# A change to a kernel

A Trainium2 kernel in Tile. Each change is traced through the code before it is run; then its result is given, and at the end why.

## The inputs

From the reference program:

~~~python
kernel_name = 'mk_adj_preln_d2_adj_512_5e125e'
~~~

The reference program's inputs, by name, type and shape:

~~~text
x: float32 [128, 128, 512]
adj: float32 [128, 128, 128]
L0_gnn_W1: float32 [1024, 512]
L0_gnn_b1: float32 [1024]
L0_gnn_gamma: float32 [1024]
L0_gnn_beta: float32 [1024]
L0_gnn_W2: float32 [512, 1024]
L0_gnn_b2: float32 [512]
L1_gnn_W: float32 [512, 1024]
~~~

## The kernel

This version passes the check below.

~~~python
from contextlib import ExitStack
import concourse.bass as bass
import concourse.tile as tile
from concourse import mybir
from concourse._compat import with_exitstack
FP = mybir.dt.float32
AF = mybir.ActivationFunctionType
ALU = mybir.AluOpType
AX = mybir.AxisListType
PSUM = bass.MemoryType.PSUM
DRAM = bass.MemoryType.DRAM
EPS_LN = 1e-5
EPS_DEG = 1e-6
TINY = 1.1754943508222875e-38
@with_exitstack
def gnn_kernel(
    ctx: ExitStack,
    tc: tile.TileContext,
    x: bass.AP,
    adj: bass.AP,
    w1t: bass.AP,
    b1: bass.AP,
    gamma: bass.AP,
    beta: bass.AP,
    w2t: bass.AP,
    b2: bass.AP,
    wt: bass.AP,
    out: bass.AP,
):
    nc = tc.nc
    N, C, D = x.shape
    DH = w1t.shape[1]
    P = 128
    B = 32
    Q = P // B
    KD, KH = D // P, DH // P
    NP = N // 2
    assert C == P and D == 512 and DH == 2 * D and N % 2 == 0
    ADD, SUB, MUL, MAX = ALU.add, ALU.subtract, ALU.mult, ALU.max
    const = ctx.enter_context(tc.tile_pool(name="const", bufs=1))
    pool = ctx.enter_context(tc.tile_pool(name="pool", bufs=2))
    dram = ctx.enter_context(tc.tile_pool(name="dram", bufs=3, space=DRAM))
    psum = ctx.enter_context(tc.tile_pool(name="psum", bufs=6, space=PSUM))
    def bank(name):
        return psum.tile([P, 512], FP, tag="w", name=name)
    def small_bank(name):
        return psum.tile([P, 512], FP, tag="n", name=name, bufs=2)
    X, ADJ, ADJB = {}, {}, {}
    def load_blocks(dst, src):
        for j in range(Q):
            nc.sync.dma_start(
                out=dst[B * j : B * (j + 1)].rearrange("b g (i a) -> b g i a", a=B),
                in_=src.rearrange("g (i b) (j a) -> j b g i a", b=B, a=B)[j],
            )
    def load(p):
        pair = slice(2 * p, 2 * p + 2)
        X[p] = pool.tile([P, 2, D], FP, tag="x", name="x_t", bufs=4)
        ADJB[p] = pool.tile([P, 2, P], FP, tag="adjb", name="adjb")
        ADJ[p] = pool.tile([P, 2, P], FP, tag="adj", name="adj_t")
        nc.sync.dma_start(out=X[p], in_=x[pair].rearrange("g c d -> c g d"))
        load_blocks(ADJB[p], adj[pair])
        nc.sync.dma_start(out=ADJ[p], in_=adj[pair].rearrange("g c e -> c g e"))
    b1_bc = const.tile([P, DH], FP, name="b1_bc")
    b2_bc = const.tile([P, D], FP, name="b2_bc")
    gb = const.tile([P, 2, KH], FP, name="gb")
    eps = const.tile([P, 1], FP, name="eps")
    nc.vector.memset(eps, EPS_LN)
    def operands(tag, k, n):
        return {m: const.tile([P, k, n], FP, name=tag + m)
                for m in ("b11", "b21", "b22", "t1", "t2", "t3", "t4")}
    w1, w2, w3 = operands("w1", 2, 512), operands("w2", 4, 256), operands("w3", 2, 512)
    BLOCKS = (("b11", 0, 0), ("b21", 1, 0), ("t3", 0, 1), ("b22", 1, 1))
    def load_w1():
        for m, rows, cols in BLOCKS:
            nc.scalar.dma_start(
                out=w1[m],
                in_=w1t[256 * rows : 256 * rows + 256, 512 * cols : 512 * cols + 512]
                .rearrange("(k p) h -> p k h", p=P))
    def load_small():
        for jj in range(Q):
            for i, v in enumerate((beta, gamma)):
                nc.sync.dma_start(
                    out=gb[B * jj : B * (jj + 1), i].rearrange("a (l h) -> a l h", h=2),
                    in_=v.rearrange("(l a) (j h) -> j a l h", a=B, j=Q)[jj])
        nc.sync.dma_start(out=b2_bc, in_=b2.partition_broadcast(P))
    def vector_of(i, k):
        c = 2 * (k % 4) + k // 4
        return gb[:, i, c : c + 1]
    def load_w2():
        for jj in range(Q):
            src = w2t.rearrange("(j k a) o -> j a k o", j=Q, a=B)[jj]
            for m, rows, cols in BLOCKS:
                nc.sync.dma_start(
                    out=w2[m][B * jj : B * (jj + 1)],
                    in_=src[:, 4 * rows : 4 * rows + 4, 256 * cols : 256 * cols + 256])
    def load_w3():
        for jj in range(Q):
            src = wt.rearrange("(n j k a) o -> j a n k o", n=2, j=Q, a=B)[jj]
            for m, rows, cols in BLOCKS:
                nc.gpsimd.dma_start(out=w3[m][B * jj : B * (jj + 1)],
                                    in_=src[:, cols, 2 * rows : 2 * rows + 2, :])
    def weight_sums(w, eng):
        eng.tensor_tensor(w["t1"], w["t3"], w["b11"], SUB)
        nc.gpsimd.tensor_tensor(w["t3"], w["b22"], w["t3"], SUB)
        eng.tensor_tensor(w["t2"], w["b22"], w["t1"], SUB)
        eng.tensor_tensor(w["t4"], w["b21"], w["t2"], SUB)
    c0 = const.tile([P, D], FP, name="c0")
    def beta_products():
        pc = bank("pc")
        for k in range(KH):
            betas = pool.tile([P, P], FP, tag="betas", name="betas")
            nc.vector.tensor_copy(betas, vector_of(0, k).to_broadcast([P, P]))
            for cols, ms in enumerate((("b11", "b21"), ("t3", "b22"))):
                nc.tensor.matmul(pc[:, 256 * cols : 256 * cols + 256], betas,
                                 w2[ms[k // 4]][:, k % 4, :], start=(k == 0 and cols == 0),
                                 stop=(k == KH - 1), skip_group_check=True)
        nc.vector.tensor_copy(c0, pc)
    def scale_w2(m, rows):
        for k in range(4):
            nc.scalar.activation(w2[m][:, k, :], w2[m][:, k, :], AF.Copy,
                                 scale=vector_of(1, 4 * rows + k))
    def ln_stats(src, mv, tag):
        width = src.shape[-1]
        st = pool.tile([P, width // 512, 6], FP, tag=tag + "st", name="st")
        for i in range(width // 512):
            nc.vector.bn_stats(st[:, i, :], src[:, i * 512 : (i + 1) * 512])
        nc.vector.bn_aggr(mv, st.rearrange("p i s -> p (i s)"))
    def ln_scale(mv, tag):
        sd = pool.tile([P, 2], FP, tag=tag + "sd", name="sd")
        nc.scalar.activation(sd, mv[:, :, 1], AF.Sqrt, bias=eps)
        rs = pool.tile([P, 2, 2], FP, tag=tag + "rs", name="rs")
        nc.vector.reciprocal(rs[:, 0, :], sd)
        nc.vector.scalar_tensor_tensor(rs[:, 1, :], mv[:, :, 0], -1.0, rs[:, 0, :], MUL, MUL)
        return rs
    def seven(w, left, kk, n, hooks, fill):
        A, Bb, Cc = bank("pA"), bank("pB"), bank("pC")
        A, Bb, Cc = A[:, :n], Bb[:, :n], Cc[:, :n]
        def product(dst, lhs, rhs, first):
            for k in range(kk):
                nc.tensor.matmul(dst, left[lhs](k), w[rhs][:, k, :], start=(first and k == 0),
                                 stop=(k == kk - 1), skip_group_check=True)
        for name, dst, lhs, rhs, first in (
            ("p1", A, "a11", "b11", True),
            ("p2", Bb, "a12", "b21", True),
            ("p6", A, "s2", "t2", False),
            ("p5", Cc, "s1", "t1", True),
            ("p7", A, "s3", "t3", False),
            ("fill", None, None, None, None),
            ("p4", A, "a22", "t4", False),
            ("p3", Cc, "s4", "b22", False),
        ):
            if dst is None:
                for f in fill:
                    f()
            else:
                product(dst, lhs, rhs, first)
            if hooks["bg"]:
                for f in hooks["bg"].pop(0):
                    f()
            if name in hooks:
                hooks[name](A, Bb, Cc)
    MV, RS = {}, {}
    HT, ANT, SB, S, DN = ({} for _ in range(5))
    H0, L1, R, NT, L2, G, X1, H3, H3T, L3, GB, OP, PZ, PS = ({} for _ in range(14))
    def stats(p, kind, g):
        if (kind, p) not in MV:
            MV[kind, p] = pool.tile([P, 2, 2], FP, tag=f"mv{kind}", name="mv")
        src = R[p][g] if kind == 2 else (X if kind == 1 else X1)[p][:, g, :]
        ln_stats(src, MV[kind, p][:, g, :], f"l{kind}")
    def scales(p, kind):
        RS[kind, p] = ln_scale(MV.pop((kind, p)), f"l{kind}")
    def prep_adj(p):
        a = ADJ.pop(p)
        deg = pool.tile([P, 2], FP, tag="deg", name="deg")
        nc.vector.tensor_reduce(deg, a, AX.X, ADD)
        nc.vector.tensor_scalar(deg, deg, EPS_DEG, None, MAX)
        nc.vector.reciprocal(deg, deg)
        nc.vector.tensor_tensor(a, a, deg.unsqueeze(2).to_broadcast([P, 2, P]), MUL)
        d = dram.tile([2, P, P], FP, tag="and", name="an_scratch")
        nc.sync.dma_start(out=d.rearrange("g c e -> c g e"), in_=a)
        anb = pool.tile([P, 2, P], FP, tag="anb", name="anb", bufs=1)
        load_blocks(anb, d)
        ANT[p] = anb
    def prep_incidence(p, part):
        if part == 0:
            at = pool.tile([P, 2, P], FP, tag="ht", name="adjt", bufs=1)
            nc.vector.transpose(at.rearrange("p g c -> p (g c)"),
                                ADJB.pop(p).rearrange("p g c -> p (g c)"))
            SB[p] = pool.tile([P, 2, P + 1], FP, tag="sb", name="sb", bufs=1)
            nc.vector.tensor_copy(SB[p][:, :, P : P + 1], at[:, :, 0:1])
            nc.vector.tensor_scalar(at, at, 0.0, None, ALU.not_equal)
            HT[p] = at
            return
        cnt = pool.tile([P, 2], FP, tag="cnt", name="cnt")
        nc.vector.tensor_reduce(cnt, HT[p], AX.X, ADD)
        nc.vector.tensor_scalar(cnt, cnt, 1.0, None, MAX)
        nc.vector.reciprocal(cnt, cnt)
        nc.vector.tensor_tensor(SB[p][:, :, :P], HT[p], cnt.unsqueeze(2).to_broadcast([P, 2, P]), MUL)
    def prep_norm(p, g):
        rs = RS[1, p]
        if p not in H0:
            H0[p] = pool.tile([P, 2, D], FP, tag="h0", name="h0", bufs=1)
        nc.scalar.activation(H0[p][:, g, :], X[p][:, g, :], AF.Relu,
                             bias=rs[:, 1, g : g + 1], scale=rs[:, 0, g : g + 1])
    def residual(p, g):
        nc.gpsimd.tensor_tensor(X[p][:, g, :], X[p][:, g, :], H0[p][:, g, :], ADD)
        nc.gpsimd.tensor_tensor(X[p][:, g, :], X[p][:, g, :], b2_bc, ADD)
    def prep_ant(p):
        anb = ANT[p]
        ANT[p] = pool.tile([P, 2, P], FP, tag="ant", name="ant", bufs=4)
        nc.vector.transpose(ANT[p].rearrange("p g c -> p (g c)"), anb.rearrange("p g c -> p (g c)"))
    def node_matrix(p):
        ps = small_bank("ps_s")
        sb, ht = SB.pop(p), HT.pop(p)
        for g in range(2):
            nc.tensor.matmul(ps[:, g * 256 : g * 256 + P + 1], ht[:, g, :], sb[:, g, :],
                             start=True, stop=True)
        v = ps.rearrange("p (g c) -> p g c", g=2)
        S[p] = pool.tile([P, 2, P], FP, tag="s", name="s", bufs=3)
        nc.scalar.activation(S[p], v[:, :, :P], AF.Copy)
        inv = pool.tile([P, 2], FP, tag="inv", name="inv")
        nc.vector.tensor_scalar(inv, v[:, :, P], TINY, None, MAX)
        nc.vector.reciprocal(inv, inv)
        DN[p] = pool.tile([P, 2], FP, tag="dinv", name="dinv", bufs=4)
        nc.vector.scalar_tensor_tensor(DN[p], v[:, :, P], 0.0, inv, ALU.is_gt, MUL)
    def left_tiles(tag, names, k):
        return {m: pool.tile([P, k, P], FP, tag=tag + m, name=tag + m, bufs=1) for m in names}
    def chunked(tiles):
        return {m: (lambda k, t=t: t[:, k, :]) for m, t in tiles.items()}
    def conv1_nodes(p):
        h = H0[p]
        pz = []
        for g in range(2):
            z = small_bank("pz")
            for k in range(KD):
                nc.tensor.matmul(z[:, k * P : (k + 1) * P], h[:, g, k * P : (k + 1) * P],
                                 S[p][:, g, :], start=True, stop=True)
            pz.append(z.rearrange("p (k c) -> p k c", k=KD))
        PZ[p] = pz
    def conv1_left(p):
        pz = PZ.pop(p)
        l = left_tiles("z", ("a11", "a12", "a22", "s1", "s2", "s3", "s4"), 2)
        nc.scalar.activation(l["a11"], pz[0][:, :2], AF.Copy)
        nc.scalar.activation(l["a22"], pz[1][:, 2:], AF.Copy)
        nc.scalar.activation(l["a12"], pz[0][:, 2:], AF.Copy)
        nc.vector.tensor_tensor(l["s1"], pz[1][:, :2], l["a22"], ADD)
        nc.vector.tensor_tensor(l["s3"], l["a11"], pz[1][:, :2], SUB)
        nc.gpsimd.tensor_tensor(l["s2"], l["s1"], l["a11"], SUB)
        nc.gpsimd.tensor_tensor(l["s4"], l["a12"], l["s2"], SUB)
        L1[p] = chunked(l)
    def conv1_weights(p, bg, fill):
        dn = DN[p]
        ra, rb = (pool.tile([P, DH], FP, tag="r", name="r", bufs=3) for _ in range(2))
        R[p] = [ra, rb]
        lo, hi = slice(0, 512), slice(512, 1024)
        da, db = dn[:, 0:1], dn[:, 1:2]
        stt = nc.vector.scalar_tensor_tensor
        def p7(A, Bb, Cc):
            nc.scalar.activation(rb[:, hi], A, AF.Copy, scale=db)
            stt(rb[:, hi], Cc, db, rb[:, hi], MUL, ADD)
            nc.gpsimd.tensor_tensor(rb[:, hi], rb[:, hi], b1_bc[:, hi], ADD)
        def p3(A, Bb, Cc):
            stt(ra[:, hi], Cc, da, ra[:, hi], MUL, ADD)
            for h in (lo, hi):
                nc.gpsimd.tensor_tensor(ra[:, h], ra[:, h], b1_bc[:, h], ADD)
        seven(w1, L1.pop(p), 2, 512, {
            "bg": bg,
            "p1": lambda A, Bb, Cc: nc.scalar.activation(ra[:, lo], A, AF.Copy, scale=da),
            "p2": lambda A, Bb, Cc: stt(ra[:, lo], Bb, da, ra[:, lo], MUL, ADD),
            "p6": lambda A, Bb, Cc: nc.scalar.activation(ra[:, hi], A, AF.Copy, scale=da),
            "p7": p7,
            "p4": lambda A, Bb, Cc: stt(rb[:, lo], A, db, b1_bc[:, lo], MUL, ADD),
            "p3": p3,
        }, fill)
    def inner_relu(p, g):
        nc.scalar.activation(R[p][g], R[p][g], AF.Relu)
    def inner_norm(p, g):
        rs = RS[2, p]
        nc.scalar.activation(R[p][g], R[p][g], AF.Identity, bias=rs[:, 1, g : g + 1],
                             scale=rs[:, 0, g : g + 1])
    def inner_transpose(p, g):
        t = pool.tile([P, Q, B, KH], FP, tag="bt", name="bt", bufs=1)
        nc.vector.transpose(t.rearrange("p j b k -> p j k b"),
                            R[p][g].rearrange("p (j k b) -> p j k b", j=Q, k=KH))
        d = dram.tile([P, DH], FP, tag="nd", name="n_scratch")
        nc.sync.dma_start(out=d, in_=t.rearrange("p j b k -> p (j b k)"))
        nt = pool.tile([P, P, KH], FP, tag="nt", name="nt")
        for jj in range(Q):
            nc.sync.dma_start(
                out=nt[B * jj : B * (jj + 1)].rearrange("a (i b) k -> a i (b k)", b=B),
                in_=d.rearrange("(i a) (j e) -> j a i e", a=B, j=Q)[jj])
        NT[p, g] = nt
    def conv2_left(p, *names):
        if p not in L2:
            L2[p] = {m: pool.tile([P, 4, P], FP, tag="n" + m, name="n" + m, bufs=1)
                     for m in ("a11", "a12", "a22", "s1", "s2", "s3", "s4")}
        l = L2[p]
        na, nb = (NT[p, g].rearrange("p c k -> p k c") if (p, g) in NT else None for g in range(2))
        tt, copy = nc.vector.tensor_tensor, nc.scalar.activation
        for m in names:
            if m == "a11":
                copy(l[m], na[:, :4], AF.Copy)
            elif m == "a12":
                copy(l[m], na[:, 4:], AF.Copy)
            elif m == "a22":
                copy(l[m], nb[:, 4:], AF.Copy)
            elif m == "s1":
                tt(l[m], nb[:, :4], nb[:, 4:], ADD)
            elif m == "s2":
                tt(l[m], l["s1"], l["a11"], SUB)
            elif m == "s3":
                tt(l[m], na[:, :4], nb[:, :4], SUB)
            elif m == "s4":
                nc.gpsimd.tensor_tensor(l[m], l["a12"], l["s2"], SUB)
    def conv2_weights(p, bg, fill):
        G[p] = g = pool.tile([P, 2, D], FP, tag="g", name="g", bufs=1)
        lo, hi = slice(0, 256), slice(256, 512)
        tt, copy = nc.vector.tensor_tensor, nc.scalar.activation
        def p7(A, Bb, Cc):
            copy(g[:, 1, hi], A, AF.Copy)
            tt(g[:, 1, hi], Cc, g[:, 1, hi], ADD)
            nc.gpsimd.tensor_tensor(g[:, 1, hi], g[:, 1, hi], c0[:, hi], ADD)
        def p3(A, Bb, Cc):
            tt(g[:, 0, hi], Cc, g[:, 0, hi], ADD)
            nc.gpsimd.tensor_tensor(g[:, 0, :], g[:, 0, :], c0, ADD)
        seven(w2, chunked(L2.pop(p)), 4, 256, {
            "bg": bg,
            "p1": lambda A, Bb, Cc: copy(g[:, 0, lo], A, AF.Copy),
            "p2": lambda A, Bb, Cc: tt(g[:, 0, lo], Bb, g[:, 0, lo], ADD),
            "p6": lambda A, Bb, Cc: copy(g[:, 0, hi], A, AF.Copy),
            "p7": p7,
            "p4": lambda A, Bb, Cc: tt(g[:, 1, lo], A, c0[:, lo], ADD),
            "p3": p3,
        }, fill)
    def conv2_nodes(p):
        g, s = G.pop(p), S.pop(p)
        for i in (1, 0):
            py = small_bank("py")
            nc.tensor.matmul(py, s[:, i, :], g[:, i, :], start=True, stop=True)
            PS[p, i] = py
    def conv2_out(p, g):
        if p not in X1:
            X1[p] = pool.tile([P, 2, D], FP, tag="x1", name="x1")
        nc.vector.scalar_tensor_tensor(X1[p][:, g, :], PS.pop((p, g)), DN[p][:, g : g + 1],
                                       X[p][:, g, :], MUL, ADD)
    def layer1_norm(p, g):
        rs = RS[3, p]
        if p not in H3:
            H3[p] = pool.tile([P, 2, D], FP, tag="h3", name="h3", bufs=1)
        nc.scalar.activation(H3[p][:, g, :], X1[p][:, g, :], AF.Relu,
                             bias=rs[:, 1, g : g + 1], scale=rs[:, 0, g : g + 1])
    def layer1_transpose(p, g):
        t = pool.tile([P, Q, B, KD], FP, tag="hbt", name="hbt")
        nc.vector.transpose(t.rearrange("p j b k -> p j k b"),
                            H3[p][:, g, :].rearrange("p (j k b) -> p j k b", j=Q, k=KD))
        d = dram.tile([P, D], FP, tag="hd", name="h_scratch")
        nc.sync.dma_start(out=d, in_=t.rearrange("p j b k -> p (j b k)"))
        if p not in H3T:
            H3T[p] = pool.tile([P, 2, P, KD], FP, tag="h3t", name="h3t", bufs=1)
        for jj in range(Q):
            nc.sync.dma_start(
                out=H3T[p][B * jj : B * (jj + 1), g].rearrange("a (i b) k -> a i (b k)", b=B),
                in_=d.rearrange("(i a) (j e) -> j a i e", a=B, j=Q)[jj])
    def layer1_left(p):
        t = H3T.pop(p)
        na, nb = (t[:, g].rearrange("p c k -> p k c") for g in range(2))
        l = left_tiles("h", ("s1", "s2", "s3", "s4"), 2)
        nc.vector.tensor_tensor(l["s1"], nb[:, :2], nb[:, 2:], ADD)
        nc.vector.tensor_tensor(l["s3"], na[:, :2], nb[:, :2], SUB)
        nc.gpsimd.tensor_tensor(l["s2"], l["s1"], na[:, :2], SUB)
        nc.gpsimd.tensor_tensor(l["s4"], na[:, 2:], l["s2"], SUB)
        L3[p] = chunked(l) | {
            "a11": lambda k: t[:, 0, :, k],
            "a12": lambda k: t[:, 0, :, 2 + k],
            "a22": lambda k: t[:, 1, :, 2 + k],
        }
    def layer1_weights(p, bg, fill):
        GB[p] = gb_t = pool.tile([P, 2, D], FP, tag="gb", name="gb_t", bufs=1)
        o = pool.tile([P, D], FP, tag="oa", name="oa", bufs=1)
        tt, copy = nc.vector.tensor_tensor, nc.scalar.activation
        def p7(A, Bb, Cc):
            copy(gb_t[:, 1, :], A, AF.Copy)
            tt(gb_t[:, 1, :], Cc, gb_t[:, 1, :], ADD)
        def p3(A, Bb, Cc):
            tt(gb_t[:, 0, :], Cc, gb_t[:, 0, :], ADD)
            OP[p] = A, Bb, o
        seven(w3, L3.pop(p), 2, 512, {
            "bg": bg,
            "p1": lambda A, Bb, Cc: copy(o, A, AF.Copy),
            "p6": lambda A, Bb, Cc: copy(gb_t[:, 0, :], A, AF.Copy),
            "p7": p7,
            "p3": p3,
        }, fill)
    def aggregate(p):
        A, Bb, o = OP[p]
        g, an = GB.pop(p), ANT.pop(p)
        nc.tensor.matmul(A, an[:, 1, :], g[:, 1, :], start=False, stop=True, skip_group_check=True)
        nc.tensor.matmul(Bb, an[:, 0, :], g[:, 0, :], start=False, stop=True, skip_group_check=True)
    def finish(p):
        A, Bb, o = OP.pop(p)
        x1 = X1[p]
        nc.vector.scalar_tensor_tensor(x1[:, 1, :], A, 0.0, x1[:, 1, :], MAX, ADD)
        nc.vector.tensor_tensor(o, Bb, o, ADD)
        nc.vector.scalar_tensor_tensor(x1[:, 0, :], o, 0.0, x1[:, 0, :], MAX, ADD)
        nc.sync.dma_start(out=out[2 * p : 2 * p + 2].rearrange("g c d -> c g d"), in_=x1)
    def at(p, f, *a):
        return [lambda: f(p, *a)] if 0 <= p < NP else []
    def run(stage, p, bg, fill):
        if 0 <= p < NP:
            stage(p, bg, fill)
            return
        for i, fs in enumerate(bg):
            for f in (fill if i == 5 else []) + fs:
                f()
    def first(t):
        run(conv1_weights, t, [
            at(t + 2, load) + at(t - 2, stats, 3, 1) + at(t - 1, conv2_left, "a11")
            + at(t - 2, stats, 3, 0),
            at(t - 2, scales, 3) + at(t - 1, conv2_left, "a12", "s3"),
            at(t - 2, layer1_norm, 1) + at(t - 1, conv2_left, "s2", "s4"),
            at(t - 2, layer1_norm, 0) + at(t - 2, layer1_transpose, 1),
            at(t - 2, layer1_transpose, 0),
            [],
            at(t - 3, finish),
            at(t - 1, conv2_left, "a22") + at(t + 1, prep_ant),
        ], at(t - 3, aggregate) + at(t + 1, node_matrix))
    def second(t, adj_of=None):
        run(conv2_weights, t - 1, [
            at(t, inner_relu, 1) + at(t + 2 if adj_of is None else adj_of, prep_adj),
            at(t, stats, 2, 1),
            at(t, inner_relu, 0) + at(t - 2, layer1_left),
            at(t + 1, prep_norm, 0) + at(t, stats, 2, 0),
            at(t, scales, 2) + at(t + 1, prep_norm, 1),
            at(t, inner_norm, 1) + at(t + 2, prep_incidence, 0),
            at(t + 1, conv1_left),
            at(t, inner_norm, 0) + at(t, inner_transpose, 1),
        ], at(t + 1, conv1_nodes))
    def third(t):
        run(layer1_weights, t - 2, [
            at(t + 2, prep_incidence, 1) + at(t + 1, residual, 1),
            at(t, inner_transpose, 0) + at(t + 1, residual, 0),
            at(t + 2, stats, 1, 0),
            at(t + 2, stats, 1, 1),
            at(t + 2, scales, 1),
            [],
            at(t - 1, conv2_out, 1) + at(t - 1, conv2_out, 0),
            at(t, conv2_left, "s1"),
        ], at(t - 1, conv2_nodes))
    def head():
        load_w1()
        load(0)
        nc.sync.dma_start(out=b1_bc, in_=b1.partition_broadcast(P))
        load(1)
        load_w2()
        load_small()
        for g in range(2):
            stats(0, 1, g)
        scales(0, 1)
        prep_incidence(0, 0)
        prep_incidence(0, 1)
        for g in range(2):
            prep_norm(0, g)
        node_matrix(0)
        conv1_nodes(0)
        weight_sums(w1, nc.vector)
        conv1_left(0)
        conv1_weights(0, [
            at(0, residual, 1) + at(0, residual, 0) + at(1, prep_incidence, 0),
            at(1, prep_incidence, 1),
            at(1, stats, 1, 0),
            at(1, stats, 1, 1) + at(1, scales, 1),
            at(0, prep_adj) + at(2, load),
            at(1, prep_norm, 1),
            at(1, prep_norm, 0),
            [],
        ], at(1, node_matrix))
        conv1_nodes(1)
        conv1_left(1)
        inner_relu(0, 1)
        stats(0, 2, 1)
        inner_relu(0, 0)
        stats(0, 2, 0)
        scales(0, 2)
        beta_products()
        for g in (1, 0):
            inner_norm(0, g)
            inner_transpose(0, g)
        conv1_weights(1, [
            [lambda: scale_w2("b11", 0)] + at(0, prep_ant),
            at(2, prep_incidence, 0) + at(2, prep_incidence, 1) + at(1, prep_adj) + at(3, load),
            [lambda: scale_w2("t3", 0)] + at(2, stats, 1, 0),
            at(2, stats, 1, 1) + at(2, scales, 1),
            [lambda: scale_w2("b22", 1)] + at(1, residual, 1) + at(1, residual, 0),
            [lambda: scale_w2("b21", 1)],
            [lambda: weight_sums(w2, nc.vector)],
            at(1, prep_ant),
        ], at(2, node_matrix))
        conv2_left(0, "a11", "a12", "s1", "s3", "s2", "s4", "a22")
        second(1, 2)
        load_w3()
        weight_sums(w3, nc.gpsimd)
        prep_ant(2)
        prep_adj(3)
        third(1)
    def tail(t):
        p = t - 1
        conv2_nodes(p)
        run(layer1_weights, t - 2, [
            [],
            at(p, conv2_out, 1) + at(p, conv2_out, 0) + at(p, stats, 3, 1) + at(p, stats, 3, 0),
            at(p, scales, 3),
            at(p, layer1_norm, 1) + at(p, layer1_norm, 0),
            at(p, layer1_transpose, 1) + at(p, layer1_transpose, 0),
            [],
            [],
            [],
        ], [])
        aggregate(t - 2)
        layer1_left(p)
        finish(t - 2)
        layer1_weights(p, [[]] * 8, [])
        aggregate(p)
        finish(p)
    with tc.manual_schedule():
        head()
        for t in range(2, NP):
            first(t)
            second(t)
            third(t)
        first(NP)
        second(NP)
        tail(NP)
_OUT = ((128, 128, 512), "float32")
def kernel(x, adj, L0_gnn_W1, L0_gnn_b1, L0_gnn_gamma, L0_gnn_beta, L0_gnn_W2, L0_gnn_b2, L1_gnn_W):
    import numpy as np
    import concourse.bacc as bacc
    from concourse.bass_utils import run_bass_kernel_spmd
    given = {
        "x": np.asarray(x),
        "adj": np.asarray(adj),
        "w1t": np.asarray(L0_gnn_W1).T,
        "b1": np.asarray(L0_gnn_b1),
        "gamma": np.asarray(L0_gnn_gamma).reshape(-1, 128).T,
        "beta": np.asarray(L0_gnn_beta).reshape(-1, 128).T,
        "w2t": np.asarray(L0_gnn_W2).T,
        "b2": np.asarray(L0_gnn_b2),
        "wt": np.asarray(L1_gnn_W).T,
    }
    nc = bacc.Bacc("TRN2", target_bir_lowering=False, num_devices=1)
    arrays, args = {}, []
    for name, a in given.items():
        a = np.ascontiguousarray(a)
        arrays[f"in_{name}_dram"] = a
        args.append(nc.dram_tensor(f"in_{name}_dram", a.shape, mybir.dt.from_np(a.dtype), kind="ExternalInput").ap())
    shape, dtype = _OUT
    args.append(nc.dram_tensor("out_dram", shape, mybir.dt.from_np(np.dtype(dtype)), kind="ExternalOutput").ap())
    with tile.TileContext(nc) as tc:
        gnn_kernel(tc, *args)
    r = run_bass_kernel_spmd(nc, [arrays], core_ids=[0])
    return r.results[0]["out_dram"]
~~~

## The check

Each version is built for the chip and then run in the instruction-level simulator with its race detector on. The run must end, and the outputs must be finite and agree with the reference within bounds. A version can fail by a data race, a semaphore race, a deadlock, NaN or inf, wrong values, a read of memory that it has not written, or a refusal by the build. The simulator fills memory that was never written with NaN and refuses most reads of bytes that still belong to an earlier tile. Tile gives a tile its slot at its first write; tiles of one tag take their slots in the order in which the code first writes them, while other ready work may be reordered; a deadlock over slots is found when the kernel is built.

## Change 1, to the kernel above

~~~diff
--- before.py
+++ after.py
@@ -46,19 +46,19 @@
     def small_bank(name):
         return psum.tile([P, 512], FP, tag="n", name=name, bufs=2)
     X, ADJ, ADJB = {}, {}, {}
-    def load_blocks(dst, src):
+    def load_blocks(dst, src, queue=nc.sync):
         for j in range(Q):
-            nc.sync.dma_start(
+            queue.dma_start(
                 out=dst[B * j : B * (j + 1)].rearrange("b g (i a) -> b g i a", a=B),
                 in_=src.rearrange("g (i b) (j a) -> j b g i a", b=B, a=B)[j],
             )
-    def load(p):
+    def load(p, queue=nc.sync):
         pair = slice(2 * p, 2 * p + 2)
         X[p] = pool.tile([P, 2, D], FP, tag="x", name="x_t", bufs=4)
         ADJB[p] = pool.tile([P, 2, P], FP, tag="adjb", name="adjb")
         ADJ[p] = pool.tile([P, 2, P], FP, tag="adj", name="adj_t")
         nc.sync.dma_start(out=X[p], in_=x[pair].rearrange("g c d -> c g d"))
-        load_blocks(ADJB[p], adj[pair])
+        load_blocks(ADJB[p], adj[pair], queue)
         nc.sync.dma_start(out=ADJ[p], in_=adj[pair].rearrange("g c e -> c g e"))
     b1_bc = const.tile([P, DH], FP, name="b1_bc")
     b2_bc = const.tile([P, D], FP, name="b2_bc")
@@ -82,7 +82,6 @@
                 nc.sync.dma_start(
                     out=gb[B * jj : B * (jj + 1), i].rearrange("a (l h) -> a l h", h=2),
                     in_=v.rearrange("(l a) (j h) -> j a l h", a=B, j=Q)[jj])
-        nc.sync.dma_start(out=b2_bc, in_=b2.partition_broadcast(P))
     def vector_of(i, k):
         c = 2 * (k % 4) + k // 4
         return gb[:, i, c : c + 1]
@@ -105,16 +104,20 @@
         eng.tensor_tensor(w["t2"], w["b22"], w["t1"], SUB)
         eng.tensor_tensor(w["t4"], w["b21"], w["t2"], SUB)
     c0 = const.tile([P, D], FP, name="c0")
+    BC = {}
+    def spread_beta():
+        BC[0] = pool.tile([P, KH, P], FP, tag="nt", name="betas")
+        for k in range(KH):
+            nc.vector.tensor_copy(BC[0][:, k, :], vector_of(0, k).to_broadcast([P, P]))
     def beta_products():
-        pc = bank("pc")
+        BC[1] = pc = bank("pc")
         for k in range(KH):
-            betas = pool.tile([P, P], FP, tag="betas", name="betas")
-            nc.vector.tensor_copy(betas, vector_of(0, k).to_broadcast([P, P]))
             for cols, ms in enumerate((("b11", "b21"), ("t3", "b22"))):
-                nc.tensor.matmul(pc[:, 256 * cols : 256 * cols + 256], betas,
+                nc.tensor.matmul(pc[:, 256 * cols : 256 * cols + 256], BC[0][:, k, :],
                                  w2[ms[k // 4]][:, k % 4, :], start=(k == 0 and cols == 0),
                                  stop=(k == KH - 1), skip_group_check=True)
-        nc.vector.tensor_copy(c0, pc)
+    def beta_rows():
+        nc.vector.tensor_copy(c0, BC[1])
     def scale_w2(m, rows):
         for k in range(4):
             nc.scalar.activation(w2[m][:, k, :], w2[m][:, k, :], AF.Copy,
@@ -161,6 +164,7 @@
                 hooks[name](A, Bb, Cc)
     MV, RS = {}, {}
     HT, ANT, SB, S, DN = ({} for _ in range(5))
+    HB = {}
     H0, L1, R, NT, L2, G, X1, H3, H3T, L3, GB, OP, PZ, PS = ({} for _ in range(14))
     def stats(p, kind, g):
         if (kind, p) not in MV:
@@ -349,18 +353,20 @@
             H3[p] = pool.tile([P, 2, D], FP, tag="h3", name="h3", bufs=1)
         nc.scalar.activation(H3[p][:, g, :], X1[p][:, g, :], AF.Relu,
                              bias=rs[:, 1, g : g + 1], scale=rs[:, 0, g : g + 1])
-    def layer1_transpose(p, g):
-        t = pool.tile([P, Q, B, KD], FP, tag="hbt", name="hbt")
-        nc.vector.transpose(t.rearrange("p j b k -> p j k b"),
+    def layer1_blocks(p, g):
+        if p not in HB:
+            HB[p] = pool.tile([P, 2, Q, B, KD], FP, tag="hbt", name="hbt", bufs=1)
+        nc.vector.transpose(HB[p][:, g].rearrange("p j b k -> p j k b"),
                             H3[p][:, g, :].rearrange("p (j k b) -> p j k b", j=Q, k=KD))
-        d = dram.tile([P, D], FP, tag="hd", name="h_scratch")
-        nc.sync.dma_start(out=d, in_=t.rearrange("p j b k -> p (j b k)"))
-        if p not in H3T:
-            H3T[p] = pool.tile([P, 2, P, KD], FP, tag="h3t", name="h3t", bufs=1)
+    def layer1_transpose(p):
+        d = dram.tile([2, P, D], FP, tag="hd", name="h_scratch")
+        nc.sync.dma_start(out=d.rearrange("g c e -> c g e"),
+                          in_=HB.pop(p).rearrange("p g j b k -> p g (j b k)"))
+        H3T[p] = t = pool.tile([P, 2, P, KD], FP, tag="h3t", name="h3t", bufs=1)
         for jj in range(Q):
             nc.sync.dma_start(
-                out=H3T[p][B * jj : B * (jj + 1), g].rearrange("a (i b) k -> a i (b k)", b=B),
-                in_=d.rearrange("(i a) (j e) -> j a i e", a=B, j=Q)[jj])
+                out=t[B * jj : B * (jj + 1)].rearrange("a g (i b) k -> a (g i) (b k)", b=B),
+                in_=d.rearrange("g (i a) (j e) -> j a (g i) e", a=B, j=Q)[jj])
     def layer1_left(p):
         t = H3T.pop(p)
         na, nb = (t[:, g].rearrange("p c k -> p k c") for g in range(2))
@@ -394,15 +400,20 @@
     def aggregate(p):
         A, Bb, o = OP[p]
         g, an = GB.pop(p), ANT.pop(p)
+        nc.tensor.matmul(Bb, an[:, 0, :], g[:, 0, :], start=False, stop=True, skip_group_check=True)
         nc.tensor.matmul(A, an[:, 1, :], g[:, 1, :], start=False, stop=True, skip_group_check=True)
-        nc.tensor.matmul(Bb, an[:, 0, :], g[:, 0, :], start=False, stop=True, skip_group_check=True)
     def finish(p):
         A, Bb, o = OP.pop(p)
         x1 = X1[p]
-        nc.vector.scalar_tensor_tensor(x1[:, 1, :], A, 0.0, x1[:, 1, :], MAX, ADD)
         nc.vector.tensor_tensor(o, Bb, o, ADD)
         nc.vector.scalar_tensor_tensor(x1[:, 0, :], o, 0.0, x1[:, 0, :], MAX, ADD)
-        nc.sync.dma_start(out=out[2 * p : 2 * p + 2].rearrange("g c d -> c g d"), in_=x1)
+        if p == NP - 1:
+            nc.sync.dma_start(out=out[2 * p], in_=x1[:, 0, :])
+        nc.vector.scalar_tensor_tensor(x1[:, 1, :], A, 0.0, x1[:, 1, :], MAX, ADD)
+        if p == NP - 1:
+            nc.sync.dma_start(out=out[2 * p + 1], in_=x1[:, 1, :])
+        else:
+            nc.sync.dma_start(out=out[2 * p : 2 * p + 2].rearrange("g c d -> c g d"), in_=x1)
     def at(p, f, *a):
         return [lambda: f(p, *a)] if 0 <= p < NP else []
     def run(stage, p, bg, fill):
@@ -413,28 +424,33 @@
             for f in (fill if i == 5 else []) + fs:
                 f()
     def first(t):
+        left = [at(t - 1, conv2_left, *m) for m in (("a11",), ("a12", "s3"), ("s2", "s4"), ("a22",))]
+        if t == 2:
+            left = [[]] * 3 + [at(t - 1, conv2_left, "a11", "a12", "s1", "s3", "s2", "s4", "a22")]
         run(conv1_weights, t, [
-            at(t + 2, load) + at(t - 2, stats, 3, 1) + at(t - 1, conv2_left, "a11")
-            + at(t - 2, stats, 3, 0),
-            at(t - 2, scales, 3) + at(t - 1, conv2_left, "a12", "s3"),
-            at(t - 2, layer1_norm, 1) + at(t - 1, conv2_left, "s2", "s4"),
-            at(t - 2, layer1_norm, 0) + at(t - 2, layer1_transpose, 1),
-            at(t - 2, layer1_transpose, 0),
+            at(t + 2, load) + at(t - 2, stats, 3, 1) + left[0] + at(t - 2, stats, 3, 0),
+            at(t - 2, scales, 3) + left[1],
+            at(t - 2, layer1_norm, 1) + left[2],
+            at(t - 2, layer1_norm, 0) + at(t - 2, layer1_blocks, 1),
+            at(t - 2, layer1_blocks, 0) + at(t - 2, layer1_transpose),
             [],
             at(t - 3, finish),
-            at(t - 1, conv2_left, "a22") + at(t + 1, prep_ant),
+            left[3] + at(t + 1, prep_ant),
         ], at(t - 3, aggregate) + at(t + 1, node_matrix))
-    def second(t, adj_of=None):
+    def second(t):
+        late = t == NP
         run(conv2_weights, t - 1, [
-            at(t, inner_relu, 1) + at(t + 2 if adj_of is None else adj_of, prep_adj),
+            at(t, inner_relu, 1) + at(t + 2, prep_adj),
             at(t, stats, 2, 1),
-            at(t, inner_relu, 0) + at(t - 2, layer1_left),
+            at(t, inner_relu, 0) + ([] if late else at(t - 2, layer1_left)),
             at(t + 1, prep_norm, 0) + at(t, stats, 2, 0),
             at(t, scales, 2) + at(t + 1, prep_norm, 1),
             at(t, inner_norm, 1) + at(t + 2, prep_incidence, 0),
             at(t + 1, conv1_left),
             at(t, inner_norm, 0) + at(t, inner_transpose, 1),
         ], at(t + 1, conv1_nodes))
+        if late:
+            layer1_left(t - 2)
     def third(t):
         run(layer1_weights, t - 2, [
             at(t + 2, prep_incidence, 1) + at(t + 1, residual, 1),
@@ -447,16 +463,17 @@
             at(t, conv2_left, "s1"),
         ], at(t - 1, conv2_nodes))
     def head():
+        load(0, nc.scalar)
         load_w1()
-        load(0)
-        nc.sync.dma_start(out=b1_bc, in_=b1.partition_broadcast(P))
+        for dst, src in ((b1_bc, b1), (b2_bc, b2)):
+            nc.sync.dma_start(out=dst, in_=src.partition_broadcast(P))
         load(1)
+        load_small()
         load_w2()
-        load_small()
         for g in range(2):
             stats(0, 1, g)
+        prep_incidence(0, 0)
         scales(0, 1)
-        prep_incidence(0, 0)
         prep_incidence(0, 1)
         for g in range(2):
             prep_norm(0, g)
@@ -470,54 +487,74 @@
             at(1, stats, 1, 0),
             at(1, stats, 1, 1) + at(1, scales, 1),
             at(0, prep_adj) + at(2, load),
+            at(1, prep_norm, 0),
             at(1, prep_norm, 1),
-            at(1, prep_norm, 0),
-            [],
+            [spread_beta],
         ], at(1, node_matrix))
         conv1_nodes(1)
+        inner_relu(0, 1)
         conv1_left(1)
-        inner_relu(0, 1)
         stats(0, 2, 1)
         inner_relu(0, 0)
         stats(0, 2, 0)
         scales(0, 2)
         beta_products()
+        inner_norm(0, 1)
+        inner_transpose(0, 1)
+        inner_norm(0, 0)
+        prep_incidence(2, 0)
+        prep_incidence(2, 1)
+        inner_transpose(0, 0)
+        conv1_weights(1, [
+            [lambda: scale_w2("b11", 0)] + at(0, prep_ant) + at(1, residual, 1) + at(1, residual, 0),
+            [lambda: scale_w2("b21", 1)],
+            [lambda: scale_w2("t3", 0)] + at(1, prep_adj) + at(3, load),
+            at(2, stats, 1, 0) + at(2, stats, 1, 1),
+            [lambda: scale_w2("b22", 1), beta_rows] + at(2, scales, 1),
+            at(2, prep_norm, 0) + at(2, prep_norm, 1),
+            [lambda: weight_sums(w2, nc.vector)],
+            at(1, prep_ant) + [load_w3],
+        ], at(2, node_matrix))
+        conv1_nodes(2)
+        conv2_left(0, "a11", "a12", "s1", "s3", "s2", "s4", "a22")
+        conv2_weights(0, [
+            at(1, inner_relu, 1) + at(2, prep_adj),
+            at(1, stats, 2, 1),
+            at(1, inner_relu, 0),
+            at(1, stats, 2, 0),
+            at(1, scales, 2),
+            at(1, inner_norm, 1) + at(3, prep_incidence, 0),
+            at(2, conv1_left),
+            at(1, inner_norm, 0) + at(1, inner_transpose, 1),
+        ], [])
+        weight_sums(w3, nc.gpsimd)
+        conv2_nodes(0)
+        prep_incidence(3, 1)
+        inner_transpose(1, 0)
         for g in (1, 0):
-            inner_norm(0, g)
-            inner_transpose(0, g)
-        conv1_weights(1, [
-            [lambda: scale_w2("b11", 0)] + at(0, prep_ant),
-            at(2, prep_incidence, 0) + at(2, prep_incidence, 1) + at(1, prep_adj) + at(3, load),
-            [lambda: scale_w2("t3", 0)] + at(2, stats, 1, 0),
-            at(2, stats, 1, 1) + at(2, scales, 1),
-            [lambda: scale_w2("b22", 1)] + at(1, residual, 1) + at(1, residual, 0),
-            [lambda: scale_w2("b21", 1)],
-            [lambda: weight_sums(w2, nc.vector)],
-            at(1, prep_ant),
-        ], at(2, node_matrix))
-        conv2_left(0, "a11", "a12", "s1", "s3", "s2", "s4", "a22")
-        second(1, 2)
-        load_w3()
-        weight_sums(w3, nc.gpsimd)
+            residual(2, g)
+            conv2_out(0, g)
+            stats(3, 1, g)
+        scales(3, 1)
         prep_ant(2)
         prep_adj(3)
-        third(1)
     def tail(t):
         p = t - 1
         conv2_nodes(p)
         run(layer1_weights, t - 2, [
             [],
             at(p, conv2_out, 1) + at(p, conv2_out, 0) + at(p, stats, 3, 1) + at(p, stats, 3, 0),
-            at(p, scales, 3),
-            at(p, layer1_norm, 1) + at(p, layer1_norm, 0),
-            at(p, layer1_transpose, 1) + at(p, layer1_transpose, 0),
+            at(p, scales, 3) + at(p, layer1_norm, 1) + at(p, layer1_norm, 0)
+            + at(p, layer1_blocks, 1) + at(p, layer1_blocks, 0) + at(p, layer1_transpose),
+            [],
+            [],
             [],
             [],
             [],
         ], [])
         aggregate(t - 2)
+        finish(t - 2)
         layer1_left(p)
-        finish(t - 2)
         layer1_weights(p, [[]] * 8, [])
         aggregate(p)
         finish(p)
~~~

### Trace

1. Hunks in order.
- `load_blocks`/`load` gain `queue=nc.sync`; only the ADJB blocks follow the queue.
- The `b2_bc` load leaves `load_small`.
- `spread_beta` builds `BC[0]`, [P, 8, 128] in tag "nt"; `beta_products` leaves `pc` (tag "w") in `BC[1]`; `beta_rows` copies it to `c0`. Tag "betas" goes.
- `layer1_blocks` fills `HB[p]` (tag "hbt", bufs=1); `layer1_transpose(p)` moves both graphs through "hd" [2, P, D] into "h3t".
- `aggregate`/`finish` swap order and split the last store.
- `first`: `left` lists, with a special case at t=2. `second`: `late` moves `layer1_left`.
- `head`: loads reordered; `second(1, 2)` and `third(1)` written out by hand.
- `tail`: layer-1 normalisation and transpose at background entry 2; `finish(t - 2)` before `layer1_left(p)`.

2. Merged DMA patterns. The destination is `"a g (i b) k -> a (g i) (b k)"`: i steps 32*4 = 128, has 4 values, and g steps 512 = 4*128, so the group merges. The source is `"g (i a) (j e) -> j a (g i) e"`: i steps 32*512 = 16384, g steps 65536 = 4*16384, so it merges too. Both are [32, 8, 128], with g outer on both sides. Destination partitions come from dim 0 alone, as the Trainium skill's SBUF page asks. Row i*32+a, column j*128+e lands at the address the old per-g code gave.

3. Are all of `HB[p]` and `d` written before they are read? `layer1_blocks` runs for g=1 then g=0, then the transpose, in both `first` and `tail`. The scratch store covers g, c and e in full. Closed. In size, hbt was 2*2048 bytes and is 4096; betas drops 1024; BC[0] is 8*128*4 = 4096, equal to an nt tile. SBUF does not grow.

4. Tag "nt", bufs=2. First writes: BC[0] (slot 0), NT[0,1] (slot 1), NT[0,0]. Does the third wait for something behind it? BC[0] is last read by the matmuls of `beta_products`, written before both `inner_transpose` calls. Those matmuls need only w2 and gb, whose sync loads are far earlier. NT[1,1] comes in entry 7 of `conv2_weights(0)`, after the full `conv2_left(0, ...)`; NT[1,0] follows likewise. NT[2,1] comes in `second(2)`, after `left[3]` of `first(2)` read NT[1,*]. No cycle.

5. Tag "w", bufs=6, with `pc` alive longer. conv1_weights(0) takes 3 banks, pc a fourth, conv1_weights(1) two more and one freed by the first stage. `beta_rows` at entry 4 needs only the finished beta matmuls. Then conv2_weights(0) takes three with pc free. The first reader of `c0` is p7 of `conv2_weights(0)`, after `beta_rows`. Is w2 scaled before the beta products read it? `beta_products()` precedes every `scale_w2`, and the dependency is tracked by tile. The scales of b11, b21, t3 and b22 sit at entries 0, 1, 2 and 4, and the sums at 6: all four blocks are scaled before subtraction.

6. Tag "n", bufs=2. Order: ps_s(1), pz(1) twice, ps_s(2), pz(2) twice, py twice, ps_s(3). pz(1) is read by `conv1_left(1)` before conv1_weights(1); ps_s(2) is evacuated inside `node_matrix(2)`; pz(2) is read at entry 6 of conv2_weights(0), whose fill is now `[]`, before `conv2_nodes(0)`; py is read by `conv2_out(0,g)` before `first(2)`. Closed.

7. The removed calls. `second(1, 2)` held relu, stats 2, scales 2, norm and transpose of pair 1, prep_adj(2), prep_norm(2,*), prep_incidence(3,0), conv1_nodes(2), conv1_left(2): each appears once. `third(1)` held prep_incidence(3,1), residual(2,*), inner_transpose(1,0), stats(3,1,*), scales(3,1), conv2_nodes(0), conv2_out(0,*) and conv2_left(1,"s1"). All are present, the last inside the t=2 `left[3]`, where s1 precedes s3, s2 and s4. Every background list has eight entries.

8. Single-slot tiles in the new head. H0[2] is written at entry 5 of conv1_weights(1). H0[1] was read by conv1_nodes(1) and by residual(1,*) at entry 0; RS[1,2] exists from entry 4. X[2] is normalised before residual(2). ht/sb: prep_incidence(2,*) follows node_matrix(1), the fill of conv1_weights(0), and ADJB[2] was loaded at its entry 4. prep_incidence(3,0) follows node_matrix(2).
anb: prep_ant(0) at entry 0 precedes prep_adj(1) at entry 2; prep_ant(1) precedes prep_adj(2); prep_ant(2) precedes prep_adj(3). ADJ[3] in load(3) follows prep_adj(1). The "r" slots: rb of pair 2 needs the slot of rb or ra of pair 1, read last by inner_transpose(1,1) and inner_transpose(1,0), both ahead of `first(2)`.

9. X, 4 slots: load(4) in first(2) needs X[0], last read by `conv2_out(0, g)` in the head. L2 tiles: conv2_weights(0) is issued before the writes for pair 1. ANT[4] in first(3) entry 7 needs ANT[0], released by aggregate(0) in that stage's fill. All have an earlier release.

10. The tail. H3T[NP-1] is first written at entry 2 of layer1_weights(NP-2), while p4 (entry 6) still reads `a22` from H3T[NP-2], with bufs=1. Does this hang? The waiting instructions are the four sync loads. Between entry 2 and p4 nothing that PE needs goes through sync: scalar and vector hold the norms, block transposes and p6/p7 hooks, fed by conv2_nodes issued before. p7 waits for the p6 copy, which sits behind the scalar norms; those wait for vector stats, which wait for py. The chain ends there. The earlier code met the same overlap at entry 4, also before p4, and the argument holds independently. HB[NP-1] needs only the scratch store of HB[NP-2] from first(NP), ahead of the blocked loads.

11. `late`: layer1_left(NP-2) runs after conv2_weights(NP-1) and before the tail's layer1_weights(NP-2), so L3 exists. In `tail`, `finish(t - 2)` precedes `layer1_weights(p)`, so "oa" is free; GB is free after aggregate.

12. `finish`: Bb and A are separate banks, each accumulated with start=False after its own group's start. x1[:, 0] is stored while x1[:, 1] is being written: disjoint columns. out[126] and out[127] are each written once.

13. Early loads: X[0] still goes on sync and ADJB[0] on scalar, each into its own tile, with readers ordered by dependencies. b2_bc is written before residual(0). gb is loaded before `spread_beta`. The Trainium skill's DMA page gives no order across queues, but the completion waits Tile adds supply it.

14. Weighing: no fault was found. The riskiest access is the H3T[NP-1] write moved to entry 2; it closes because p4 on PE depends on nothing behind the blocked sync loads. The forecast is a pass.

Verdict before the run: it passes the check (chance of passing: 90 in 100).

### Result

The version passed the check.

## Why change 1 passed

A near version deadlocked:

~~~text
DeadlockException: Deadlock detected!
Tile oa_17825 (needed by I-17831, InstActivation from kernel.py::395) is waiting for a slot of tag 'oa' (without tag= or offset=, a tile's tag is its name) of pool 'pool' (bufs=1); all of that tag's slots are held by oa_17765.
If the tiles on a line above must be live at the same time, raise bufs= for their tag or give some of them another tag.
  line 592, in kernel: with tile.TileContext(nc) as tc:
~~~

From that version to this one:

~~~diff
--- before.py
+++ after.py
@@ -553,6 +553,8 @@
             [],
         ], [])
+        aggregate(t - 2)
+        finish(t - 2)
         layer1_left(p)
-        layer1_weights(p, [[]] * 5 + [[], at(t - 2, finish), []], at(t - 2, aggregate))
+        layer1_weights(p, [[]] * 8, [])
         aggregate(p)
         finish(p)
~~~

The place that could most easily break is the tail, where two `layer1_weights` stages follow each other directly. Each takes one "oa" tile with bufs=1, first written by the `p1` hook `copy(o, A, AF.Copy)` and last read in `finish` by `scalar_tensor_tensor(x1[:, 0, :], o, ...)`. This version writes `aggregate(t - 2)` and `finish(t - 2)` before `layer1_weights(p, [[]] * 8, [])`, so the old tile is released first.

The near version put `at(t - 2, aggregate)` in the fill and `at(t - 2, finish)` at entry 6 of the second stage. The message names an InstActivation waiting for "oa", whose one slot another "oa" tile holds; this copy is the only activation in the code that writes an "oa" tile. The copy needs a slot that only `finish` releases. `finish` needs the aggregate matmuls. On PE these stand behind `p6`, which accumulates into the bank A that the blocked copy must still read. That closes the cycle. The slot rule comes from the message and the check's text, the order from the code. The original kernel was protected in the same way: its `finish(t - 2)` also preceded the second stage.

The "h3t" overlap in the first tail stage is harmless, because `p4` on PE needs nothing queued behind the blocked sync loads.

The trace in hindsight. Step 11 decided it: `finish(t - 2)` before `layer1_weights(p)` frees "oa", and `aggregate` frees GB. It is brief and does not follow the cycle through `p1` and `p6`, but the stated order is the one the near version lacked. Step 14 ranked the "h3t" write at entry 2 as the riskiest access; the chain that step 10 follows for it through scalar, vector and PE holds. The recounts stand: nt 4096 bytes, hbt 2 x 2048 against 4096, betas 1024, eight background entries, outputs 126 and 127. The pass settles the slot doubts of steps 4 to 6 and 8 to 11 for the build and the merged DMA patterns of step 2 for the simulator; the chip was not run.

To carry over. When two stages that share a bufs=1 tag are placed back to back, check that the earlier tile's last reader, and the matmuls it needs, are written before the later stage's first write to that tag, or that nothing they need or are queued behind waits for that write or for anything queued behind it.
